# A change to a kernel

A Trainium2 kernel in raw Bass. Each change is traced through the code before it is run; then its result is given, and at the end why.

## The inputs

From the reference program:

~~~python
kernel_name = 'mk_prb_d1_jaxref_r8_8cc22e'
~~~

The reference program's inputs, by name, type and shape:

~~~text
L0_attn_x: float32 [32, 256, 128]
L0_attn_Wq: float32 [128, 128]
L0_attn_Wk: float32 [128, 128]
L0_attn_Wv: float32 [128, 256]
L0_attn_Wg: float32 [128, 256]
L0_attn_Wgk: float32 [128, 4]
L0_attn_bgk: float32 [4]
L0_attn_Wo: float32 [256, 128]
L0_attn_gnorm_w: float32 [64]
L0_ffn_gate_w: float32 [128, 8]
L0_ffn_w1: float32 [8, 128, 512]
L0_ffn_b1: float32 [8, 512]
L0_ffn_w2: float32 [8, 512, 128]
L0_ffn_b2: float32 [8, 128]
~~~

## The kernel

This version passes the check below. Parts that the changes do not touch are left out, as marked.

~~~python
from contextlib import ExitStack
import concourse.bass as bass
from concourse import mybir
ALU = mybir.AluOpType
ACT = mybir.ActivationFunctionType
AX = mybir.AxisListType
F32 = mybir.dt.float32
BF16 = mybir.dt.bfloat16
I32 = mybir.dt.int32
F32R = mybir.dt.float32r
P = 128
LN_EPS = 1e-5
RMS_EPS = 1e-5
GATE_NORM = 16.0
def turn(i, j, d, n):
    return i + (j + d) // n, (j + d) % n
def inside(i, j, d, n):
    return not isinstance(i, int) or 0 <= i * 2 + j + d < n
class Chain:
    def __init__(self, eng, sem, per_step):
        self.eng, self.sem, self.per_step = eng, sem, per_step
    def begin(self, step):
        self.base, self.n = step * self.per_step, 0
    def up(self, ins):
        ins.then_inc(self.sem, 1)
        self.n += 1
    def wait(self):
        self.eng.wait_ge(self.sem, self.base + self.n)
    def end(self):
        assert self.n == self.per_step
def build_layer(nc, x, Wq, Wk, Wv, Wg, Wgk, bgk, Wo, gnorm_w, gate_w, w1, b1, w2, b2, out):
    SEQS, SEQ, D = x.shape
    TOKENS = SEQS * SEQ
    TILES = TOKENS // P
    H = Wgk.shape[1]
# ... lines 36 to 38 left out
    EXP, _, FF = w1.shape
    FC = FF // P
    NL = EXP + H
    assert D == P and H * DK == P and SEQ == 2 * P and HV == 2 * P and FF == 4 * P
    GT = 4
# ... lines 44 to 47 left out
    LS = P // GT
    R = 8
    BLOCKS = TILES + EXP - 1
    TURNS = -(-BLOCKS // R)
# ... lines 52 to 58 stand in the diff
    TH = TILES * H
    KC = TE // P
# ... lines 61 to 68 stand in the diff
        def sb(name, shape, dt=F32):
            return ctx.enter_context(nc.sbuf_tensor(name, shape, dt))
        def ps(name, shape):
            return ctx.enter_context(nc.psum_tensor(name, shape, F32))
        def sem(name):
            return ctx.enter_context(nc.semaphore(name))
# ... lines 75 to 80 left out
        before = sb("before", [P, P], BF16)
# ... lines 82 to 86 left out
        ids = sb("ids", [P, TILES], I32)
# ... lines 88 to 99 left out
        wr_pad = sb("wr_pad", [P, LS])
        wo_raw = sb("wo_raw", [P, 2, D])
        wo_sb = sb("wo_sb", [P, 2, D])
        gn_col = sb("gn_col", [P, 1])
# ... lines 104 to 119 stand in the diff
        ex = sb("ex", [P, TILES, EXP])
        sumex = sb("sumex", [P, TILES])
# ... lines 122 to 137 left out
        nb_i = sb("nb_i", [EXP, P], I32)
        nb = sb("nb", [EXP, P], BF16)
        first_of = sb("first_of", [EXP, HT, EXP], BF16)
        up_to_e = sb("up_to_e", [EXP, EXP], BF16)
        ends = sb("ends", [P, EXP])
# ... lines 143 to 149 stand in the diff
        x_hi = [sb(f"x_hi{j}", [P, SEQ], F32R) for j in range(2)]
        x_lo = [sb(f"x_lo{j}", [P, SEQ], F32R) for j in range(2)]
        gcB = [sb(f"gcB{j}", [P, 2 * H, P]) for j in range(2)]
        E = [sb(f"E{j}", [P, 2, H * P]) for j in range(2)]
        qb = sb("qb", [P, 2, SEQ])
# ... lines 155 to 163 left out
        pr = sb("pr", [P, 2, H * P])
        sq = sb("sq", [P, 2, HV])
        ms = [sb(f"ms{j}", [P, 2 * H]) for j in range(2)]
        msn = [sb(f"msn{j}", [P, 2 * H]) for j in range(2)]
        rms = [sb(f"rms{j}", [P, 2 * H]) for j in range(2)]
# ... lines 169 to 182 stand in the diff
        psKS = ps("psKS", [P, 512])
        psA = ps("psA", [P, 2, 512])
        psO = ps("psO", [P, 512])
        psT = ps("psT", [P, 512])
        ps_terms = [psKS[:, 0:2 * HC], psT[:, P:P + 2 * HC]]
# ... lines 188 to 192 left out
        w_loaded = sem("w_loaded")
        gc_stored = [sem(f"gc_stored{a}") for a in range(2)]
# ... lines 195 to 201 stand in the diff
        dve_stats = sem("dve_stats")
        rstd_ready = sem("rstd_ready")
        xt_ps_ready = sem("xt_ps_ready")
        xT_copied = sem("xT_copied")
# ... lines 206 to 226 left out
        rows_made = sem("rows_made")
        blank_made = sem("blank_made")
# ... lines 229 to 231 left out
        band_made = sem("band_made")
        dve_late = sem("dve_late")
# ... lines 234 to 239 stand in the diff
        qk_ready = sem("qk_ready")
        vg_ready = sem("vg_ready")
# ... lines 242 to 262 left out
        res_ready = sem("res_ready")
# ... lines 264 to 266 left out
        sidx_ready = sem("sidx_ready")
        xgn_ready = sem("xgn_ready")
        xgT_ps_ready = sem("xgT_ps_ready")
        xgT_copied = sem("xgT_copied")
        w_copied = sem("w_copied")
# ... lines 272 to 282 stand in the diff
        ps_pair = [psA, psVG]
        block = ctx.enter_context(nc.Block(no_gpsimd_drain=True))
        @block.sync
        def _(sp):
            def load_x(g):
                sp.dma_start(x_all[:, g * GT:(g + 1) * GT, 0:D], x_t[:, g * GT:(g + 1) * GT, :]).then_inc(x_loaded[g], 16)
            for g in range(GROUPS - GT):
                load_x(g)
            sp.dma_start(bgk_bc[:], bgk.partition_broadcast(P)).then_inc(small_loaded, 16)
            for a in range(2):
                sp.dma_start(gn_col[a * DV:(a + 1) * DV, :], gnorm_w.rearrange("(d a) -> d a", a=1)).then_inc(small_loaded, 16)
            sp.dma_start(b1_rows[:], b1.rearrange("e (c f) -> (e c) f", f=P)).then_inc(small_loaded, 16)
            sp.dma_start(wo_raw[:], Wo.rearrange("(a p) d -> p a d", p=P)).then_inc(small_loaded, 16)
            for g in range(GROUPS - GT, GROUPS):
                load_x(g)
# ... lines 298 to 303 stand in the diff
                sp.wait_ge(act_decay, a * DECAY_N + 4)
                sp.dma_start(gc_rows[:, a, :], gcT[:, a, :]).then_inc(gc_stored[a], 16)
                sp.wait_ge(act_decay, a * DECAY_N + 5)
                sp.dma_start(eq_rows[:, a, :], eqT[:, a, :]).then_inc(eq_stored[a], 16)
            store_decays(0)
            sp.wait_ge(gc_stored[0], 16)
            def load_gc(i, j):
                s = i * 2 + j
                sp.dma_start(gcB[j][:].rearrange("p h t -> p (h t)"),
                             gc_dram[bass.ds(s * 2 * H, 2 * H), :].rearrange("r t -> (r t)").partition_broadcast(P)).then_inc(gcB_loaded[j], 16)
# ... lines 314 to 323 stand in the diff
            load_gc(0, 1)
            load_eq(0, 1)
            def step(i, j):
                s = i * 2 + j
# ... lines 328 to 393 stand in the diff
            def const(ins):
# ... lines 395 to 401 left out
            nc.gpsimd.memset(centre[:], 1.0 - 1.0 / D).then_inc(first_consts, 1)
            pool.wait_ge(first_consts, 4)
            nc.gpsimd.affine_select(out=centre[:], in_=centre[:], pattern=[[1, P]], compare_op=ALU.is_equal,
                                    fill=-1.0 / D, base=0, channel_multiplier=-1).then_inc(first_consts, 1)
            nc.gpsimd.memset(wr_pad[:], 0.0).then_inc(first_consts, 1)
# ... lines 407 to 413 stand in the diff
            const(nc.gpsimd.memset(neg_half_ident[:], -0.5))
# ... lines 415 to 437 left out
            const(nc.gpsimd.iota(ids[:], pattern=[[P, TILES]], base=0, channel_multiplier=1))
            const(nc.gpsimd.iota(rev_i[:], pattern=[[-1, EXP]], base=EXP, channel_multiplier=0))
# ... lines 440 to 446 stand in the diff
                pool.wait_ge(first_band, 1)
# ... lines 448 to 455 left out
            def rms_step(i, j):
                s = i * 2 + j
                pool.wait_ge(dve_ms, (s + 1) * MS_N)
                nc.gpsimd.tensor_tensor(rms[j][:], msn[j][:], neg_half[:, 0:2 * H], ALU.pow).then_inc(rms_ready, 1)
            def row_terms():
                pool.wait_ge(dve_stats, 2 * STATS_N)
# ... lines 462 to 478 stand in the diff
                if s >= 1:
                    if 2 <= s < SEQS:
                        pool.wait_ge(dve_on, s - 1)
                    if s == 1:
                        scale_logits()
                    rms_step(*divmod(s - 1, 2))
                if s == 2:
                    finish_band()
                if s == PLACE_FROM:
                    pool.wait_ge(dve_late, LATE)
# ... lines 489 to 515 stand in the diff
                for j in range(R):
                    scatter(i, j)
            for j in range(TAIL):
                scatter(TURNS - 1, j)
            for j in range(R):
                pool.wait_ge(scattered[j], (TURNS if j < TAIL else TURNS - 1) * 16)
        @block.tensor
        def _(pe):
            def transpose_x(g):
                pe.wait_ge(x_loaded[g], 16)
                if g >= 2:
                    pe.wait_ge(xT_copied, g - 1)
# ... lines 528 to 539 left out
            ps_lgT = [psO, psKS, psO, psO]
            ps_lg = [psT, psT, psT, psT]
            def logits(S):
                pe.wait_ge(xT_copied, (S + 1) * GT)
                if S == 0:
                    pe.wait_ge(wr_padded, 1)
                if S >= 2:
# ... lines 547 to 553 stand in the diff
                pe.wait_ge(lgT_copied, S + 1)
                if S >= 1:
                    pe.wait_ge(lg_copied, S)
                if S == 2:
# ... lines 558 to 563 left out
            def decay_sums(a):
# ... lines 565 to 570 left out
                nc.tensor.matmul(psT[:, 0:P], lnv[:].rearrange("p t h -> p (t h)"), neg_half_ident[:], start=False, stop=True).then_inc(pe_decay, 1)
# ... lines 572 to 715 left out
            def step(i, j, extra=None, ahead_of_outputs=None):
                first_keys(i, j)
                proj_qk(*turn(i, j, 1, 2))
                scores(i, j)
                project_out(*turn(i, j, -2, 2))
                if extra:
                    extra()
                proj_vg(*turn(i, j, 1, 2))
                state(i, j)
                if ahead_of_outputs:
# ... lines 726 to 732 stand in the diff
            transpose_x(0)
# ... lines 734 to 800 left out
            psY = [psA[:, 0, :], psA[:, 1, :]]
            def transpose_rows(i, j):
                b = i * R + j
                pe.wait_ge(xgn_ready, b + 1)
                if not (isinstance(i, int) and b < 2):
                    pe.wait_ge(xgT_copied, b - 1)
                nc.tensor.transpose(psXT[j % 2][:, 0:P], xgn[j % 4][:], ident[:]).then_inc(xgT_ps_ready, 1)
# ... lines 808 to 817 left out
            def layer2(i, j, e):
                b = i * R + j
                pe.wait_ge(gelu_done, b + 1)
# ... lines 821 to 827 stand in the diff
                                            start=(c == 0), stop=(c == FC - 1))
                last.then_inc(y_ready, 1)
            def expert_of(b):
                return pe.value_load(be[0:1, bass.ds(b, 1)], min_val=0, max_val=EXP - 1)
            def block_step(i, j):
                layer1(i, j)
                e = expert_of(i * R + j - 1)
# ... lines 835 to 841 stand in the diff
            pe.wait_ge(qe_ready, SEQS)
# ... lines 843 to 856 left out
            pe.wait_ge(res_ready, SEQS - 1)
# ... lines 858 to 869 left out
        def _(act):
# ... lines 871 to 873 left out
            act.dma_start(wk_sb[:], Wk).then_inc(proj_loaded, 16)
# ... lines 875 to 884 stand in the diff
                nc.scalar.copy(wr_pad[:, 0:NL], psVG[:, 1, 0:NL]).then_inc(wr_padded, 1)
            def w_high():
                act.wait_ge(w_centred, 1)
                nc.scalar.copy(w_hi[:, 0:2 * P], psQK[:, 0:2 * P]).then_inc(w_hi_ready, 1)
                nc.scalar.copy(w_hi[:, 2 * P:2 * P + HV], psVG[:, 0, 0:HV]).then_inc(w_hi_ready, 1)
                nc.scalar.activation(w_hi[:, 2 * P + HV:], psVG[:, 0, HV:2 * HV], ACT.Copy, scale=0.5).then_inc(w_hi_ready, 1)
            ps_lgT = [psO, psKS, psO, psO]
            def copy_lgT(S):
                act.wait_ge(lgT_ps_ready, S + 1)
                if S >= 2:
                    act.wait_ge(lg_ps_ready, S - 1)
                nc.scalar.copy(lgT[S % 2], ps_lgT[S][:]).then_inc(lgT_copied, 1)
            def copy_lg(S):
                act.wait_ge(lg_ps_ready, S + 1)
                n = GT * GT
                nc.scalar.copy(lg[:, S * n:(S + 1) * n, :].rearrange("p (g k) n -> p g k n", k=GT),
                               psT[:].rearrange("p (k g n) -> p g k n", g=GT, n=LS)[:, :, :, 0:NL]).then_inc(lg_copied, 1)
# ... lines 902 to 920 left out
            def copy_b1():
                act.wait_ge(pe_decay, 1)
                nc.scalar.copy(w1b[:, :, FF:FF + FC], psT[:, 3 * P:3 * P + EXP * FC].rearrange("p (e c) -> p e c", c=FC)).then_inc(b1_copied, 1)
# ... lines 924 to 927 left out
            def copy_qk(i, j):
# ... lines 929 to 933 left out
                if isinstance(i, int) and s in BY_HALVES:
                    for b in range(2):
                        nc.scalar.activation(qb[:, b, :], psQK[:, 0:SEQ], ACT.Identity, scale=qmask[:, b:b + 1])
                    nc.scalar.copy(kT, psQK[:, SEQ:2 * SEQ]).then_inc(qk_copied, 1)
                else:
                    nc.scalar.copy(qk_sb[:], psQK[:]).then_inc(qk_copied, 1)
            def tanh(i, j):
                s = i * 2 + j
                act.wait_ge(vg_ready, s + 1)
                if not (isinstance(i, int) and s == 0):
# ... lines 944 to 950 stand in the diff
                act.wait_ge(vg_ready, s + 1)
                if not (isinstance(i, int) and s < 2):
                    act.wait_ge(o_ready, s - 1)
                nc.scalar.copy(v_sb[j][:], psVG[:, :, 0:HV]).then_inc(v_copied, 1)
# ... lines 955 to 964 left out
            def square(i, j):
                s = i * 2 + j
                act.wait_ge(o_ready, s + 1)
                if not (isinstance(i, int) and s == 0):
                    act.wait_ge(dve_ms, (s - 1) * MS_N + 1)
                nc.scalar.activation(sq[:].rearrange("p k n -> p (k n)"), psO[:], ACT.Square).then_inc(sq_ready, 1)
            def copy_oT(i, j):
# ... lines 972 to 975 left out
                nc.scalar.copy(oT[:].rearrange("p a t -> p (a t)"), psT[:]).then_inc(oT_copied, 1)
            def copy_last_oT():
                act.wait_ge(oT_ps_ready, SEQS)
                act.wait_ge(wo_ready, SEQS - 1)
# ... lines 980 to 986 stand in the diff
                if inside(i, j, -1, SEQS):
                    square(*turn(i, j, -1, 2))
                if inside(i, j, -2, SEQS):
                    copy_oT(*turn(i, j, -2, 2))
                if inside(i, j, 1, SEQS):
                    exp_dec(*turn(i, j, 1, 2))
                    copy_qk(*turn(i, j, 1, 2))
                if aside:
                    aside()
                if inside(i, j, 1, SEQS):
                    tanh(*turn(i, j, 1, 2))
                    copy_v(*turn(i, j, 1, 2))
            copy_xT(0)
            pad_wr()
            act.wait_ge(xT_copied, 1)
# ... lines 1002 to 1083 left out
            def block_step(i, j):
                if not (isinstance(i, int) and i * R + j + 1 >= BLOCKS):
                    copy_rows(*turn(i, j, 1, R))
                gelu(i, j)
# ... lines 1088 to 1106 left out
        def _(dve):
# ... lines 1108 to 1113 left out
            def variances(a):
                half = slice(a * HT, (a + 1) * HT)
                c_stats.wait()
                c_stats.up(nc.vector.tensor_tensor(mdif[:, half], stats[:, half, 1], stats[:, half, 4], ALU.subtract))
                c_stats.up(nc.vector.scalar_tensor_tensor(vpe[:, half], stats[:, half, 2], D * LN_EPS, stats[:, half, 5], ALU.add, ALU.add))
                c_stats.wait()
                c_stats.up(nc.vector.scalar_tensor_tensor(msq[:, half], mdif[:, half], 0.25, mdif[:, half], ALU.mult, ALU.mult))
                c_stats.wait()
                c_stats.up(nc.vector.scalar_tensor_tensor(vpe[:, half], vpe[:, half], 1.0 / D, msq[:, half], ALU.mult, ALU.add))
                c_stats.up(nc.vector.tensor_tensor(msum[:, half], stats[:, half, 1], stats[:, half, 4], ALU.add))
                assert c_stats.n == (a + 1) * STATS_N
# ... lines 1125 to 1131 stand in the diff
                c.up(ins)
                if name:
                    assert ROUTE[name] == c.n, (name, c.n)
                c.wait()
# ... lines 1136 to 1139 left out
            def w_low():
                dve.wait_ge(w_hi_ready, 1)
                nc.vector.tensor_tensor(w_lo[:, 0:2 * P], psQK[:, 0:2 * P], w_hi[:, 0:2 * P].bitcast(F32), ALU.subtract).then_inc(w_split, 1)
                dve.wait_ge(w_hi_ready, 3)
                nc.vector.tensor_tensor(w_lo[:, 2 * P:2 * P + HV], psVG[:, 0, 0:HV], w_hi[:, 2 * P:2 * P + HV].bitcast(F32), ALU.subtract).then_inc(w_split, 1)
                nc.vector.scalar_tensor_tensor(w_lo[:, 2 * P + HV:], psVG[:, 0, HV:2 * HV], 0.5, w_hi[:, 2 * P + HV:].bitcast(F32), ALU.mult, ALU.subtract).then_inc(w_split, 1)
# ... lines 1146 to 1190 left out
            def read_slots():
                for n in range(2):
                    dve.wait_ge(slot_ready, n + 1)
                    half = slice(n * HT, (n + 1) * HT)
                    nc.vector.tensor_tensor(slot_f[:, half, :], psA[:, n, SEQ:2 * SEQ].rearrange("p (t e) -> p t e", e=EXP),
                                            onehot[:, half, :], ALU.mult).then_inc(slot_read, 1)
# ... lines 1197 to 1203 stand in the diff
                c_late.wait()
            def sum_exps():
# ... lines 1206 to 1216 stand in the diff
                    nc.vector.tensor_scalar(wo_sb[:, a, :], wo_raw[:, a, :], gn_col[:, 0:1], float(DV) ** 0.5, ALU.mult, ALU.mult).then_inc(wo_scaled, 1)
            def past_ends():
                late(nc.vector.tensor_tensor(isge[:], bc(iota_f[:, 0:BLOCKS].unsqueeze(2), [P, BLOCKS, EXP - 1]),
# ... lines 1220 to 1225 left out
            def mean_square(i, j):
# ... lines 1227 to 1230 left out
                c_ms.wait()
# ... lines 1232 to 1274 left out
            def normed(i, j):
# ... lines 1276 to 1280 left out
                nc.vector.tensor_tensor(on[:].rearrange("p k (h d) -> p (k h) d", d=DV), og[:].rearrange("p k (h d) -> p (k h) d", d=DV),
                                        bc(rms[j][:].unsqueeze(2), [P, 2 * H, DV]), ALU.mult).then_inc(dve_on, 1)
            def copy_state(i, j):
# ... lines 1284 to 1287 left out
                nc.vector.tensor_tensor(S_sb[:].rearrange("p (c n) -> p c n", c=2), bc(psKS[:, HV:HV + 2 * DV].unsqueeze(1), [P, 2, 2 * DV]),
                                        headmask[:].rearrange("p (c n) -> p c n", c=2), ALU.mult).then_inc(s_copied, 1)
            def make_gate(i, j):
# ... lines 1291 to 1293 left out
                nc.vector.scalar_tensor_tensor(gate[j][:], th[:], 1.0, psVG[:, :, HV:2 * HV], ALU.add, ALU.mult).then_inc(gate_ready, 1)
# ... lines 1295 to 1303 stand in the diff
                if inside(i, j, 0, SEQS):
                    make_gate(i, j)
                if inside(i, j, 2, SEQS):
                    split_lo(*turn(i, j, 2, 2))
                if inside(i, j, -1, SEQS):
                    mean_square(*turn(i, j, -1, 2))
                if aside:
                    aside()
                if inside(i, j, 0, SEQS):
                    probs(i, j)
                    decay_k(i, j)
                if behind_keys:
                    behind_keys()
                if inside(i, j, -1, SEQS):
                    gated(*turn(i, j, -1, 2))
                if inside(i, j, 1, SEQS):
                    scale_q(*turn(i, j, 1, 2))
                if inside(i, j, -1, SEQS):
                    normed(*turn(i, j, -1, 2))
                if inside(i, j, 0, SEQS):
                    copy_state(i, j)
                if read:
                    read()
                if inside(i, j, -2, SEQS):
                    residual(*turn(i, j, -2, 2))
                if behind:
                    behind()
# ... lines 1331 to 1384 left out
            step(1, 0, read=read_counts)
            step(1, 1, aside=sum_exps, read=read_totals, behind=expert_blocks)
            dve.wait_ge(act_decay, 2 * DECAY_N)
            step(2, 0, aside=weights, behind_keys=read_ends, behind=slots_to_positions)
# ... lines 1389 to 1395 stand in the diff
                for j in range(2):
# ... lines 1397 to 1403 stand in the diff
            def copy_w(i, j, e):
                b = i * R + j
                if isinstance(i, int) and b < 4:
# ... lines 1407 to 1430 stand in the diff
                if not (isinstance(i, int) and i * R + j + 3 >= BLOCKS):
# ... lines 1432 to 1438 stand in the diff
            make_gate(last, 1)
# ... lines 1440 to 1457 left out
            residual(last, 0)
# ... lines 1459 to 1469 stand in the diff
                    e = block_step(i, j, e)
# ... lines 1471 to 1486 stand in the diff
def kernel(**inputs):
# ... lines 1488 to 1493 left out
    for name in _INS:
        a = _np.ascontiguousarray(inputs[name])
        arrays[f"in_{name}_dram"] = a
        args.append(nc.dram_tensor(f"in_{name}_dram", a.shape, _mybir.dt.from_np(a.dtype), kind="ExternalInput").ap())
    shape = inputs["L0_attn_x"].shape
    args.append(nc.dram_tensor("out_0_dram", shape, _mybir.dt.float32, kind="ExternalOutput").ap())
# ... lines 1500 to 1502 left out
~~~

## The check

Each version is built for the chip and then run in the instruction-level simulator with its race detector on. The run must end, and the outputs must be finite and agree with the reference within bounds. A version can fail by a data race, a semaphore race, a deadlock, NaN or inf, wrong values, a read of memory that it has not written, or a refusal by the build. The simulator fills memory that was never written with NaN and refuses most reads of bytes that still belong to an earlier tile.

## Change 1, to the kernel above

~~~diff
--- before.py
+++ after.py
@@ -52,7 +52,9 @@
     TAIL = BLOCKS - (TURNS - 1) * R
     ROWS = TURNS * R
     XW = D + 4
-    CLEARS = 12
+    XR = XW + D
+    XH = XR // 2
+    CLEARS = 24
     BR = ROWS // CLEARS
     WB = FF + FC + D
     TE = TILES * EXP
@@ -61,8 +63,8 @@
     BAND = (2 * KC - 1) * P
     x_t = x.rearrange("s (k p) d -> p (s k) d", p=P)
     out_rows = out.rearrange("s n d -> (s n) d")
-    out_t = out.rearrange("s (k p) d -> p (s k) d", p=P)
-    sorted_dram = nc.dram_tensor("sorted_rows", [ROWS * P, XW], F32).ap()
+    sorted_dram = nc.dram_tensor("sorted_rows", [ROWS * P, XR], F32).ap()
+    half_rows = sorted_dram.rearrange("r (a c) -> (r a) c", a=2)
     gc_dram = nc.dram_tensor("decay_rows", [TH, P], F32).ap()
     eq_dram = nc.dram_tensor("decay_exp_rows", [TH, P], F32).ap()
     with ExitStack() as ctx:
@@ -104,16 +106,16 @@
         bgk_bc = sb("bgk_bc", [P, H])
         b1_rows = sb("b1_rows", [EXP * FC, P])
         w1b = sb("w1b", [P, EXP, WB])
-        xT_all = sb("xT_all", [P, SEQS, SEQ])
-        w2_sb = xT_all[:, 0:EXP * FC * D // SEQ, :].rearrange("p s n -> p (s n)").rearrange("p (e c d) -> p e c d", c=FC, d=D)
-        x_all = sb("x_all", [P, TILES, XW])
+        x_all = sb("x_all", [P, TILES, XR])
+        xT_all = x_all[:, :, XW:XR]
+        w2_sb = xT_all[:, 0:EXP * FC, :].rearrange("p (e c) d -> p e c d", c=FC)
         stats = sb("stats", [P, TILES, 6])
         msum = sb("msum", [P, TILES])
         neg_mean = sb("neg_mean", [P, TILES])
         mdif = sb("mdif", [P, TILES])
         msq = sb("msq", [P, TILES])
         vpe = sb("vpe", [P, TILES])
-        rstd = x_all[:, :, D + 2]
+        rstd = x_all[:, :, D]
         lg = sb("lg", [P, TILES, NL])
         lmax = sb("lmax", [P, TILES])
         d_all = sb("d_all", [P, TILES, EXP])
@@ -143,7 +145,9 @@
         slot_f = sb("slot_f", [P, TILES, EXP])
         pos = sb("pos", [P, TILES])
         pos_i = sb("pos_i", [P, TILES], I32)
-        blank = sb("blank", [P, BR, XW])
+        half_f = sb("half_f", [P, 2, TILES - WHOLE])
+        half_i = sb("half_i", [P, 2, TILES - WHOLE], I32)
+        blank = sb("blank", [P, BR, XR])
         isge = sb("isge", [P, BLOCKS, EXP - 1])
         be_f = sb("be_f", [P, BLOCKS])
         be = sb("be", [P, BLOCKS], I32)
@@ -169,14 +173,13 @@
         og = sb("og", [P, 2, HV])
         on = sb("on", [P, 2, HV])
         oT = sb("oT", [P, 4, P])
-        res = [sb(f"res{j}", [P, 2, D]) for j in range(2)]
         sidx = [sb(f"sidx{j}", [P, 1], I32) for j in range(R)]
-        xg = [sb(f"xg{j}", [P, XW]) for j in range(R)]
+        xg = [sb(f"xg{j}", [P, XR]) for j in range(R)]
         xgn = [sb(f"xgn{j}", [P, D]) for j in range(4)]
         xgT = [sb(f"xgT{j}", [P, P]) for j in range(2)]
         wbuf = [t[:].rearrange("p k n -> p (k n)")[:, 0:WB] for t in (gcB[0], gcB[1], E[0], E[1])]
         hid = [t[:].rearrange("p k (c n) -> p (k c) n", n=P) for t in (v_sb[0], th)]
-        yb = [sb(f"yb{j}", [P, D]) for j in range(2)]
+        yb = [pr[:].rearrange("p r n -> p (r n)")[:, j * D:(j + 1) * D] for j in range(R)]
         yw = [sb(f"yw{j}", [P, D]) for j in range(R)]
         psQK = ps("psQK", [P, 512])
         psVG = ps("psVG", [P, 2, 512])
@@ -195,7 +198,6 @@
         eq_stored = [sem(f"eq_stored{a}") for a in range(2)]
         eqB_loaded = [sem(f"eqB_loaded{j}") for j in range(2)]
         gcB_loaded = [sem(f"gcB_loaded{j}") for j in range(2)]
-        res_stored = [sem(f"res_stored{j}") for j in range(2)]
         xg_loaded = [sem(f"xg_loaded{j}") for j in range(R)]
         scattered = [sem(f"scattered{j}") for j in range(R)]
         pool_consts = sem("pool_consts")
@@ -234,6 +236,9 @@
         wo_scaled = sem("wo_scaled")
         sort_cleared = sem("sort_cleared")
         placed = sem("placed")
+        placed_low = sem("placed_low")
+        res_placed = sem("res_placed")
+        xr_loaded = sem("xr_loaded")
         w_split = sem("w_split")
         hi_ready = sem("hi_ready")
         lo_ready = sem("lo_ready")
@@ -272,11 +277,12 @@
         h_ready = sem("h_ready")
         gelu_done = sem("gelu_done")
         y_ready = sem("y_ready")
-        dve_y = sem("dve_y")
+        y_taken = sem("y_taken")
+        y_out = sem("y_out")
         STATS_N = HT + 5
         DECAY_N = 6
         W_LOADS = 1 + EXP * (1 + FC)
-        MS_N, Y_N = 2, 2
+        MS_N = 2
         LAST = SEQS - 1
         BY_HALVES = (0, 1, LAST)
         HEADS_IN_TURN = (2, 3, 0, 1)
@@ -298,6 +304,9 @@
             cleared = sorted_dram.rearrange("(p a n) c -> p a n c", p=P, n=BR)
             def clear(k):
                 sp.dma_start(cleared[:, k:k + 1, :, :].rearrange("p a n c -> p (a n) c"), blank[:]).then_inc(sort_cleared, 16)
+            sp.wait_ge(blank_made, 2)
+            for k in range(5):
+                clear(k)
             gc_rows = gc_dram.rearrange("(a p) t -> p a t", p=P)
             eq_rows = eq_dram.rearrange("(a p) t -> p a t", p=P)
             def store_decays(a):
@@ -314,10 +323,6 @@
             def load_eq(i, j):
                 s = i * 2 + j
                 sp.dma_start(eqB[j][:], eq_dram[bass.ds((s * 2 + 1) * H, H), :].unsqueeze(1).to_broadcast([H, DK, P])).then_inc(eqB_loaded[j], 16)
-            def store_res(i, j):
-                s = i * 2 + j
-                sp.wait_ge(res_ready, s + 1)
-                sp.dma_start(out_t[:, bass.ds(s * 2, 2), :], res[j][:]).then_inc(res_stored[j], 16)
             load_gc(0, 0)
             sp.wait_ge(eq_stored[0], 16)
             load_eq(0, 0)
@@ -328,66 +333,62 @@
                 if inside(i, j, 2, SEQS):
                     sp.wait_ge(qe_ready, s + 1)
                     load_eq(i + 1, j)
-                if inside(i, j, -3, SEQS):
-                    store_res(*turn(i, j, -3, 2))
                 if inside(i, j, 2, SEQS):
                     sp.wait_ge(e_ready, s + 1)
                     load_gc(i + 1, j)
-            sp.wait_ge(blank_made, 2)
             step(0, 0)
-            clear(0)
-            clear(1)
+            for k in range(5, 8):
+                clear(k)
             step(0, 1)
             store_decays(1)
-            clear(2)
-            clear(3)
+            for k in range(8, 11):
+                clear(k)
             step(1, 0)
-            sp.dma_start(w1b[:, :, FF + FC:WB], b2.partition_broadcast(P)).then_inc(w_loaded, 16)
+            for k in range(11, 15):
+                clear(k)
             step(1, 1)
             sp.wait_ge(gc_stored[1], 16)
             sp.wait_ge(eq_stored[1], 16)
-            for j in range(2):
-                for k in range(4):
-                    clear(4 + j * 4 + k)
-                step(2, j)
+            for k in range(15, 19):
+                clear(k)
+            step(2, 0)
+            for k in range(19, CLEARS):
+                clear(k)
+            step(2, 1)
+            sp.dma_start(w1b[:, :, FF + FC:WB], b2.partition_broadcast(P)).then_inc(w_loaded, 16)
             with sp.Fori(3, 3 + EXP // 2) as i:
                 for j in range(2):
                     step(i, j)
                     e = bass.ds((i - 3) * 2 + j, 1)
                     sp.dma_start(w1b[:, e, 0:FF], w1[e, :, :].rearrange("e d f -> d e f")).then_inc(w_loaded, 16)
-            with sp.Fori(3 + EXP // 2, SEQS // 4 + 1) as i:
+            with sp.Fori(3 + EXP // 2, W2_FROM) as i:
                 for j in range(2):
                     step(i, j)
-            sp.wait_ge(hi_ready, EXP * FC * D // SEQ)
-            sp.wait_ge(lo_ready, EXP * FC * D // SEQ)
-            with sp.Fori(SEQS // 4 + 1, SEQS // 4 + 1 + EXP // 2) as i:
+            sp.wait_ge(placed_low, EXP * FC * 16)
+            with sp.Fori(W2_FROM, W2_FROM + EXP // 2) as i:
                 for j in range(2):
                     step(i, j)
-                    e = bass.ds((i - SEQS // 4 - 1) * 2 + j, 1)
+                    e = bass.ds((i - W2_FROM) * 2 + j, 1)
                     for c in range(FC):
                         sp.dma_start(w2_sb[:, e, c, :], w2[e, c * P:(c + 1) * P, :].rearrange("e f d -> f e d")).then_inc(w_loaded, 16)
-            with sp.Fori(SEQS // 4 + 1 + EXP // 2, SEQS // 2 - 1) as i:
+            with sp.Fori(W2_FROM + EXP // 2, SEQS // 2 - 1) as i:
                 for j in range(2):
                     step(i, j)
             def load_block(i, j):
                 b = i * R + j
-                if not (isinstance(i, int) and i == 0):
-                    sp.wait_ge(dve_y, (b - R + 1) * Y_N)
+                sp.wait_ge(y_out, b - R + 1)
                 sp.dma_start(xg[j][:], sorted_dram[bass.ds(b * P, P), :]).then_inc(xg_loaded[j], 16)
-            sp.wait_ge(placed, TILES * 16)
+            sp.wait_ge(placed, (TILES - EXP * FC) * 16)
             for j in range(R):
-                load_block(0, j)
-            for s in range(SEQS - 2, SEQS + 1):
-                step(s // 2, s % 2)
-            for s in range(SEQS - 2, SEQS):
-                store_res(s // 2, s % 2)
+                sp.dma_start(xg[j][:, 0:XH], sorted_dram[j * P:(j + 1) * P, 0:XH]).then_inc(xg_loaded[j], 16)
+            sp.wait_ge(res_placed, (TILES - WHOLE) * 16)
+            for j in range(R):
+                sp.dma_start(xg[j][:, XH:XR], sorted_dram[j * P:(j + 1) * P, XH:XR]).then_inc(xr_loaded, 16)
             with sp.Fori(1, TURNS - 1) as i:
                 for j in range(R):
                     load_block(i, j)
             for j in range(TAIL):
                 load_block(TURNS - 1, j)
-            for j in range(2):
-                sp.wait_ge(res_stored[j], SEQS // 2 * 16)
         @block.gpsimd
         def _(pool):
             c = [0]
@@ -407,7 +408,7 @@
             nc.gpsimd.memset(one_col[:], 1.0).then_inc(first_consts, 1)
             nc.gpsimd.memset(blank[:], 0.0).then_inc(blank_made, 1)
             pool.wait_ge(blank_made, 1)
-            nc.gpsimd.memset(blank[:, :, D + 1:D + 2], float(TOKENS)).then_inc(blank_made, 1)
+            nc.gpsimd.memset(blank[:, :, D + 3:D + 4], float(TOKENS)).then_inc(blank_made, 1)
             const(nc.gpsimd.iota(band_i[:], pattern=[[1, BAND]], base=-(KC - 1) * P + BAND, channel_multiplier=-1))
             const(nc.gpsimd.memset(upto[:], 1.0 / GATE_NORM))
             const(nc.gpsimd.memset(sixteenth[:], 1.0 / GATE_NORM))
@@ -440,7 +441,7 @@
             pool.wait_ge(pool_consts, c[0])
             const(nc.gpsimd.tensor_copy(iota_f[:], iota_i[:]))
             assert c[0] == POOL_CONSTS
-            nc.gpsimd.tensor_copy(x_all[:, :, D + 1], ids[:]).then_inc(rows_made, 1)
+            nc.gpsimd.tensor_copy(x_all[:, :, D + 3], ids[:]).then_inc(rows_made, 1)
             pool.wait_ge(proj_loaded, 4 * 16)
             nc.gpsimd.tensor_scalar(wq_sb[:], wq_sb[:], float(DK) ** -0.5, None, ALU.mult).then_inc(wq_scaled, 1)
             def finish_band():
@@ -462,17 +463,27 @@
                 pool.wait_ge(rstd_ready, 2)
                 nc.gpsimd.tensor_scalar(neg_mean[:], msum[:], -0.5, None, ALU.mult).then_inc(rows_made, 1)
                 pool.wait_ge(rows_made, 2)
-                nc.gpsimd.tensor_tensor(x_all[:, :, D + 3], neg_mean[:], rstd[:], ALU.mult).then_inc(rows_made, 1)
+                nc.gpsimd.tensor_tensor(x_all[:, :, D + 1], neg_mean[:], rstd[:], ALU.mult).then_inc(rows_made, 1)
             def scale_logits():
                 pool.wait_ge(dve_route, ROUTE["onehot"])
                 nc.gpsimd.tensor_tensor(d_all[:], d_all[:], rstd[:].unsqueeze(2).to_broadcast([P, TILES, EXP]), ALU.mult).then_inc(logits_scaled, 1)
             def place_rows(t):
                 pool.sem_inc(tick, 1)
-                nc.gpsimd.indirect_dma_start(out=sorted_dram, out_offset=bass.IndirectOffsetOnAxis(ap=pos_i[:, t:t + 1], axis=0),
-                                             in_=x_all[:, t, :], in_offset=None).then_inc(placed, 16)
+                if t < WHOLE:
+                    pool.wait_ge(res_ready, t // 2 + 1)
+                    nc.gpsimd.indirect_dma_start(out=sorted_dram, out_offset=bass.IndirectOffsetOnAxis(ap=pos_i[:, t:t + 1], axis=0),
+                                                 in_=x_all[:, t, :], in_offset=None).then_inc(placed_low if t < EXP * FC else placed, 16)
+                else:
+                    pool.wait_ge(dve_late, LATE + 6)
+                    nc.gpsimd.indirect_dma_start(out=half_rows, out_offset=bass.IndirectOffsetOnAxis(ap=half_i[:, 0, t - WHOLE:t - WHOLE + 1], axis=0),
+                                                 in_=x_all[:, t, 0:XH], in_offset=None).then_inc(placed, 16)
+            def place_res(t):
+                pool.wait_ge(res_ready, t // 2 + 1)
+                nc.gpsimd.indirect_dma_start(out=half_rows, out_offset=bass.IndirectOffsetOnAxis(ap=half_i[:, 1, t - WHOLE:t - WHOLE + 1], axis=0),
+                                             in_=x_all[:, t, XH:XR], in_offset=None).then_inc(res_placed, 16)
             def step(s):
-                t = placed_by(s - 1)
-                n = placed_by(s) - t
+                tiles = placed_in(s)
+                n = len(tiles)
                 if s == 0:
                     mask_dec(0, 0)
                     row_terms()
@@ -489,27 +500,29 @@
                     pool.wait_ge(rows_made, 3)
                     pool.wait_ge(sort_cleared, CLEARS * 16)
                 if n:
-                    place_rows(t)
+                    place_rows(tiles[0])
                 if n == 3:
-                    place_rows(t + 1)
+                    place_rows(tiles[1])
                 if s + 1 < SEQS:
                     if s >= 2:
                         pool.wait_ge(dve_on, s)
                     mask_dec(*divmod(s + 1, 2))
                 if n:
-                    place_rows(t + n - 1)
-            assert placed_by(SEQS) == TILES
+                    place_rows(tiles[-1])
+                if s * 2 - 6 >= WHOLE:
+                    place_res(s * 2 - 6)
+                    place_res(s * 2 - 5)
+            assert sorted(t for s in range(SEQS + 1) for t in placed_in(s)) == list(range(TILES))
             for s in range(SEQS + 1):
                 step(s)
+            for t in range(SEQS * 2 - 4, TILES):
+                place_res(t)
             def scatter(i, j):
                 b = i * R + j
-                pool.wait_ge(dve_y, (b + 1) * Y_N)
                 pool.wait_ge(sidx_ready, b + 1)
+                pool.wait_ge(y_out, b + 1)
                 nc.gpsimd.indirect_dma_start(out=out_rows, out_offset=bass.IndirectOffsetOnAxis(ap=sidx[j][:], axis=0),
-                                             in_=yw[j][:], in_offset=None, bounds_check=TOKENS - 1, oob_is_err=False,
-                                             compute_op=ALU.add).then_inc(scattered[j], 16)
-            for j in range(2):
-                pool.wait_ge(res_stored[j], SEQS // 2 * 16)
+                                             in_=yw[j][:], in_offset=None, bounds_check=TOKENS - 1, oob_is_err=False).then_inc(scattered[j], 16)
             for j in range(R):
                 scatter(0, j)
             for i in range(1, TURNS - 1):
@@ -547,7 +560,7 @@
                     pe.wait_ge(lgT_copied, S)
                 for q in range(GT):
                     g = S * GT + q
-                    last = nc.tensor.matmul(ps_lgT[S][q * LS:(q + 1) * LS, :], wr_pad[:], xT_flat[:, g * GT * P:(g + 1) * GT * P],
+                    last = nc.tensor.matmul(ps_lgT[S][q * LS:(q + 1) * LS, :].rearrange("p (k n) -> p k n", n=P), wr_pad[:], xT_all[:, g * GT:(g + 1) * GT, :],
                                             start=True, stop=True)
                 last.then_inc(lgT_ps_ready, 1)
             def logits_back(S):
@@ -726,7 +739,6 @@
                     ahead_of_outputs()
                 outputs(i, j)
                 transpose_on(*turn(i, j, -1, 2))
-            xT_flat = xT_all[:].rearrange("p s n -> p (s n)")
             pe.wait_ge(first_consts, 3)
             for a in range(8):
                 nc.tensor.matmul(psT[:, 0:P], ident[:], ident[:], start=True, stop=True)
@@ -821,7 +833,7 @@
                 if isinstance(i, int) and b < 2:
                     pe.wait_ge(p_ready, SEQS * 2)
                 else:
-                    pe.wait_ge(dve_y, (b - 2) * Y_N + 1)
+                    pe.wait_ge(y_taken, b - 1)
                 for c in range(FC):
                     last = nc.tensor.matmul(psY[j % 2][:, 0:D], hid[j % 2][:, c, :],
                                             w2_sb[:, bass.ds(e, 1), c, :].rearrange("p a d -> p (a d)"),
@@ -835,7 +847,7 @@
                 if not (isinstance(i, int) and i * R + j + 1 >= BLOCKS):
                     transpose_rows(*turn(i, j, 1, R))
                 layer2(*turn(i, j, -1, R), e)
-            pe.wait_ge(dve_late, LATE + 3)
+            pe.wait_ge(dve_late, LATE + 6)
             pe.wait_ge(w_loaded, W_LOADS * 16)
             first_keys(last, 1)
             scores_by_halves(last, 1)
@@ -875,10 +887,9 @@
             act.dma_start(wvg_sb[:, 0:HV], Wv).then_inc(proj_loaded, 16)
             act.dma_start(wvg_sb[:, HV:2 * HV], Wg).then_inc(proj_loaded, 16)
             act.preload_act_table_set("natural_log_exp_and_others")
-            xT_flat = xT_all[:].rearrange("p s n -> p (s n)")
             def copy_xT(g):
                 act.wait_ge(xt_ps_ready, g + 1)
-                nc.scalar.copy(xT_flat[:, g * GT * P:(g + 1) * GT * P], psA[:, g % 2, :]).then_inc(xT_copied, 1)
+                nc.scalar.copy(xT_all[:, g * GT:(g + 1) * GT, :], psA[:, g % 2, :].rearrange("p (k n) -> p k n", n=P)).then_inc(xT_copied, 1)
             def pad_wr():
                 act.wait_ge(wr_centred, 1)
                 act.wait_ge(first_consts, 6)
@@ -944,7 +955,7 @@
                     act.wait_ge(gate_ready, s)
                 for k in range(2):
                     last = nc.scalar.activation(th[:, k, :], psVG[:, k, HV:2 * HV], ACT.Tanh,
-                                                scale=x_all[:, bass.ds(s * 2 + k, 1), D + 2:D + 3].rearrange("p a d -> p (a d)"))
+                                                scale=x_all[:, bass.ds(s * 2 + k, 1), D:D + 1].rearrange("p a d -> p (a d)"))
                 last.then_inc(th_ready, 1)
             def copy_v(i, j):
                 s = i * 2 + j
@@ -980,7 +991,7 @@
                 nc.scalar.copy(oT[:].rearrange("p a t -> p (a t)"), psO[:]).then_inc(oT_copied, 1)
             def split_hi(i, j):
                 s = i * 2 + j
-                nc.scalar.copy(x_hi[j][:], xT_all[:, bass.ds(s, 1), :].rearrange("p a n -> p (a n)")).then_inc(hi_ready, 1)
+                nc.scalar.copy(x_hi[j][:].rearrange("p (k n) -> p k n", n=P), xT_all[:, bass.ds(s * 2, 2), :]).then_inc(hi_ready, 1)
             def step(i, j, aside=None):
                 if inside(i, j, 2, SEQS):
                     split_hi(*turn(i, j, 2, 2))
@@ -1125,7 +1136,7 @@
             def split_lo(i, j):
                 s = i * 2 + j
                 dve.wait_ge(hi_ready, s + 1)
-                nc.vector.tensor_tensor(x_lo[j][:], xT_all[:, bass.ds(s, 1), :].rearrange("p a n -> p (a n)"), x_hi[j][:].bitcast(F32), ALU.subtract).then_inc(lo_ready, 1)
+                nc.vector.tensor_tensor(x_lo[j][:].rearrange("p (k n) -> p k n", n=P), xT_all[:, bass.ds(s * 2, 2), :], x_hi[j][:].bitcast(F32).rearrange("p (k n) -> p k n", n=P), ALU.subtract).then_inc(lo_ready, 1)
             c = Chain(dve, dve_route, 0)
             c.begin(0)
             def then(ins, name=None):
@@ -1197,7 +1208,7 @@
             def positions():
                 dve.wait_ge(slot_read, 2)
                 then(nc.vector.tensor_reduce(pos[:], slot_f[:], AX.X, ALU.add), "all")
-            c_late = Chain(dve, dve_late, LATE + 3)
+            c_late = Chain(dve, dve_late, LATE + 6)
             c_late.begin(0)
             def late(ins):
                 c_late.up(ins)
@@ -1206,11 +1217,15 @@
                 dve.wait_ge(ex_ready, 1)
                 late(nc.vector.tensor_reduce(sumex[:], ex[:], AX.X, ALU.add))
             def weights():
-                late(nc.vector.reciprocal(x_all[:, :, D], sumex[:]))
+                late(nc.vector.reciprocal(x_all[:, :, D + 2], sumex[:]))
             def slots_to_positions():
                 read_slots()
                 positions()
                 late(nc.vector.tensor_copy(pos_i[:], pos[:]))
+            def half_positions():
+                for a in range(2):
+                    late(nc.vector.tensor_scalar(half_f[:, a, :], pos[:, WHOLE:TILES], 2.0, float(a), ALU.mult, ALU.add))
+                late(nc.vector.tensor_copy(half_i[:], half_f[:]))
             def scale_wo():
                 dve.wait_ge(small_loaded, SMALL * 16)
                 for a in range(2):
@@ -1295,9 +1310,7 @@
             def residual(i, j):
                 s = i * 2 + j
                 dve.wait_ge(wo_ready, s + 1)
-                if not (isinstance(i, int) and s < 2):
-                    dve.wait_ge(res_stored[j], i * 16)
-                nc.vector.tensor_tensor(res[j][:], psT[:, 0:2 * D].rearrange("p (k d) -> p k d", d=D), x_all[:, bass.ds(s * 2, 2), 0:D],
+                nc.vector.tensor_tensor(x_all[:, bass.ds(s * 2, 2), XW:XR], psT[:, 0:2 * D].rearrange("p (k d) -> p k d", d=D), x_all[:, bass.ds(s * 2, 2), 0:D],
                                         ALU.add).then_inc(res_ready, 1)
             def step(i, j, aside=None, behind_keys=None, read=None, behind=None):
                 s = i * 2 + j
@@ -1389,7 +1402,7 @@
             step(2, 1, aside=past_ends)
             step(3, 0, aside=count_past)
             step(3, 1, aside=block_experts)
-            step(4, 0)
+            step(4, 0, behind=half_positions)
             step(4, 1)
             c_late.end()
             with dve.Fori(5, SEQS // 2 - 1) as i:
@@ -1397,7 +1410,6 @@
                     step(i, j)
             last = SEQS // 2 - 1
             step(last, 0)
-            c_y = Chain(dve, dve_y, Y_N)
             psY = [psA[:, 0, :], psA[:, 1, :]]
             def expert_of(i, j):
                 return dve.value_load(be[0:1, bass.ds(i * R + j, 1)], min_val=0, max_val=EXP - 1)
@@ -1407,24 +1419,29 @@
                     dve.wait_ge(*[(e_ready, SEQS - 1), (e_ready, SEQS), (p_ready, SEQS * 2 - 2), (p_ready, SEQS * 2)][b])
                 else:
                     dve.wait_ge(gelu_done, b - 3)
+                    dve.wait_ge(y_taken, b - 3)
                 nc.vector.tensor_copy(wbuf[j % 4], w1b[:, bass.ds(e, 1), :].rearrange("p a n -> p (a n)")).then_inc(w_copied, 1)
             def norm_rows(i, j):
                 b = i * R + j
                 dve.wait_ge(xg_loaded[j], (i + 1) * 16)
                 if not (isinstance(i, int) and b < 4):
                     dve.wait_ge(xgT_ps_ready, b - 3)
-                nc.vector.tensor_scalar(xgn[j % 4][:], xg[j][:, 0:D], xg[j][:, D + 2:D + 3], xg[j][:, D + 3:D + 4], ALU.mult, ALU.add).then_inc(xgn_ready, 1)
+                nc.vector.tensor_scalar(xgn[j % 4][:], xg[j][:, 0:D], xg[j][:, D:D + 1], xg[j][:, D + 1:D + 2], ALU.mult, ALU.add).then_inc(xgn_ready, 1)
+            def take(i, j):
+                b = i * R + j
+                dve.wait_ge(y_ready, b + 1)
+                if not (isinstance(i, int) and i == 0):
+                    dve.wait_ge(y_out, b - R + 1)
+                nc.vector.tensor_tensor(yb[j], psY[j % 2][:, 0:D], wbuf[j % 4][:, FF + FC:WB], ALU.add).then_inc(y_taken, 1)
             def weigh(i, j):
                 b = i * R + j
-                c_y.begin(b)
+                if isinstance(i, int) and i == 0:
+                    dve.wait_ge(xr_loaded, R * 16)
                 if not (isinstance(i, int) and i == 0):
                     dve.wait_ge(scattered[j], i * 16)
-                nc.vector.tensor_copy(sidx[j][:], xg[j][:, D + 1:D + 2]).then_inc(sidx_ready, 1)
-                dve.wait_ge(y_ready, b + 1)
-                c_y.up(nc.vector.tensor_tensor(yb[j % 2][:], psY[j % 2][:, 0:D], wbuf[j % 4][:, FF + FC:WB], ALU.add))
-                c_y.wait()
-                c_y.up(nc.vector.tensor_scalar(yw[j][:], yb[j % 2][:], xg[j][:, D:D + 1], None, ALU.mult))
-                c_y.end()
+                nc.vector.tensor_copy(sidx[j][:], xg[j][:, D + 3:D + 4]).then_inc(sidx_ready, 1)
+                dve.wait_ge(y_taken, b + 1)
+                nc.vector.scalar_tensor_tensor(yw[j][:], yb[j], xg[j][:, D + 2:D + 3], xg[j][:, XW:XR], ALU.mult, ALU.add).then_inc(y_out, 1)
             def block_step(i, j, e):
                 if not (isinstance(i, int) and i * R + j + 3 >= BLOCKS):
                     copy_w(*turn(i, j, 3, R), e)
@@ -1432,7 +1449,9 @@
                     norm_rows(*turn(i, j, 3, R))
                 if j + 1 < R and not (isinstance(i, int) and i * R + j + 4 >= BLOCKS):
                     e = expert_of(*turn(i, j, 4, R))
-                weigh(i, j)
+                take(i, j)
+                if not (isinstance(i, int) and i == 0):
+                    weigh(*turn(i, j, -1, R))
                 return e
             dve.wait_ge(w_loaded, W_LOADS * 16)
             e0, e1 = expert_of(0, 0), expert_of(0, 1)
@@ -1459,11 +1478,14 @@
             norm_rows(0, 3)
             copy_w(0, 3, e)
             e = expert_of(0, 4)
-            weigh(0, 0)
+            take(0, 0)
             residual(last, 1)
-            e = block_step(0, 1, e)
-            for j in range(2, R):
+            done = 0
+            for j in range(1, R):
                 e = block_step(0, j, e)
+                while done < WEIGHED_BY[j]:
+                    weigh(0, done)
+                    done += 1
             with dve.Fori(1, TURNS - 1) as i:
                 e = expert_of(*turn(i, 0, 3, R))
                 for j in range(R):
@@ -1471,16 +1493,32 @@
             e = expert_of(TURNS - 1, 3)
             for j in range(TAIL):
                 e = block_step(TURNS - 1, j, e)
+            weigh(TURNS - 1, TAIL - 1)
 POOL_CONSTS = 27
 LATE = 3
 SMALL = 5
 SLOTS_AT = 4
 PLACE_FROM, PLACE_TO = 5, 29
+WHOLE = 54
+W2_FROM = 10
+WEIGHED_BY = [0, 0, 0, 0, 1, 3, 5, 7]
 def placed_by(s):
     n = 0
     for k in range(PLACE_FROM, min(s, PLACE_TO) + 1):
         n += 3 if k % 2 == 0 or k in (PLACE_FROM, PLACE_TO) else 2
     return n
+def placed_in(s):
+    whole, part = 0, WHOLE
+    for k in range(PLACE_FROM, s + 1):
+        tiles = []
+        for _ in range(placed_by(k) - placed_by(k - 1)):
+            if whole < min(WHOLE, (k - 2) * 2):
+                tiles.append(whole)
+                whole += 1
+            else:
+                tiles.append(part)
+                part += 1
+    return tiles if s >= PLACE_FROM else []
 ROUTE = {"az0": 4, "g0": 5, "gdiff0": 7, "az1": 15, "g1": 16, "onehot": 21, "gdiff1": 23, "count": 24, "nb": 27, "all": 29}
 _INS = ["L0_attn_x", "L0_attn_Wq", "L0_attn_Wk", "L0_attn_Wv", "L0_attn_Wg", "L0_attn_Wgk", "L0_attn_bgk", "L0_attn_Wo",
         "L0_attn_gnorm_w", "L0_ffn_gate_w", "L0_ffn_w1", "L0_ffn_b1", "L0_ffn_w2", "L0_ffn_b2"]
~~~

### Trace

1. The hunks in order.
- Constants: rows widen from XW=132 to XR=260, XH=130, CLEARS=24. `out_t` goes and `half_rows` appears.
- SBUF: `xT_all` becomes columns 132..259 of `x_all`, with `w2_sb` inside it. `half_f`/`half_i` are new, `res` is gone, `xg` is wider, `yb` is a view of `pr`.
- Semaphores: `res_stored` and `dve_y` go. `placed_low`, `res_placed`, `xr_loaded`, `y_taken`, `y_out` come.
- SP: clears move, stores of `res` go, the w2 wait changes, first-turn loads split in halves.
- Pool: columns are permuted, placement uses `placed_in`, `place_res` is new, scatter no longer accumulates.
- PE/ACT: `xT_flat` is replaced by 3-D views; waits are renamed.
- DVE: residual writes `x_all`, `half_positions` is new, `weigh` splits into `take` and `weigh`.

2. Sizes. `placed_by` gives 3+3 at k=5 and 29, 12 evens of 3, 11 odds of 2: 64, so TILES=64 and SEQS=32. Two `gn_col` halves of DV fill 128 rows, so DV=64 and H=4. EXP=8 fits R=8, with BLOCKS=71, TURNS=9, TAIL=7, ROWS=72, BR=3. EXP*FC=32. `pr` holds 2*512=1024 columns, eight `yb` of 128. Per partition, old `x_all`+`xT_all` is 33792+32768=66560, and new is 64*260*4=66560. The rest nets -48 (`blank`), -2048, +4096, -1024, +160: about 1.1 KiB of growth.

3. Columns. Writers: x in 0:D, `rstd` at D, Pool's product at D+1, reciprocal at D+2, ids at D+3. `norm_rows` reads D and D+1, `tanh` reads D, `weigh` reads D+2 and D+3, and blank's TOKENS mark is at D+3. Cut at 130, the first half holds exactly what normalising needs. Omitted lines might still name an old column; nothing printed does.

4. Are xT bytes overwritten too early? `residual(s)` writes tiles 2s, 2s+1 in DVE step s+2. `split_lo(s)` ran in step s-2 after `wait_ge(hi_ready, s + 1)`, covering ACT's read. The logits matmuls precede the `wo_ready` matmul on PE, and matmuls complete in program order. Closed by `dve.wait_ge(wo_ready, s + 1)`.

5. `placed_in` by hand. k=5: 0,1,2. k=6: 3,4,5. k=7: 6,7. k=8: 8-10. k=9: 11,12. k=10: 13-15. k=11: 16,17. k=12: limit 20, so 18,19 and part 54. k=18: 30,31,57. k=28: 50,51,62. k=29: limit 54, so 52,53,63. All 64 appear once; the assertion holds.

6. Can Pool stall on `res_ready`? At step k a whole tile is below 2(k-2), needing at most residual(k-3), done in DVE step k-1. Pool's own `rms_step(k-1)` has already waited for mean_square(k-1), which DVE issues in step k, behind that residual. No cycle.

7. SP waits `placed_low` >= 512 before i=10. Tiles 0..31 finish at Pool step 18, and SP has by then loaded decays through s=21. Progress is assured. Does w2 overwrite a row still being placed? The 32 DMAs counted are exactly tiles 0..31, and their full count means they finished. The loops 3-7, 7-10, 10-14, 14-15 cover s=6..29; steps 30 and 31 would load nothing.

8. Clears: 5+3+3+4+4+5=24, so `CLEARS * 16` is met. They need `blank_made` 2, made early by Pool. SP's last group follows step(2,0), whose `qe_ready`/`e_ready` 5 does not need Pool step 5 to finish. Shapes 128*24*3=9216 and [128,3,260] match.

9. Half indices: `late` adds 3, so 3+3+3=LATE+6=9, matching `c_late.end()`. `late` waits after each, covering `half_f` before `half_i`. Values stay under 18432, exact in fp32. `half_rows` is [18432,130], so row 2*pos+a is correct. They are made in DVE step 8, first used at Pool step 12.

10. Counts into the block phase. `placed` gets 32 DMAs = 512 = (64-32)*16. `res_placed`: 54..59 in steps 30-32, 60..63 after, 10 DMAs = 160. First-half loads read columns 0:130 while `place_res` writes 130:260: can these race? The bytes are disjoint. A detector taking an indirect write as the whole tensor would object, though concurrent row placements already share that tensor.

11. Is there a cycle through the second half? `weigh(0,0)` needs `xr_loaded` 128, needing residual(31). DVE issues `take(0, 0)`, then `residual(last, 1)`, and weighs first after block_step(0,4). Up to there, blocks 4..7 are normalised from already loaded halves. block_step(0,5) wants xg_loaded[0]=32, hence y_out 1, given. j=6 needs y_out 2 with 3 done; j=7 needs 3 with 3 done; (1,0) needs 4 with 7 done. Middle b: norm of b+3 needs b-4, while b-1 are weighed. It holds.

12. `weigh(*turn(1,0,-1,8))` is block 7 with a scattered wait of 0. The skipped `xr_loaded` wait was met earlier on DVE. The final `weigh(8,6)` completes 71; scattered totals are 9 for j<7 and 8 for j=7.

13. Reuse. `wbuf[b%4]`: `dve.wait_ge(y_taken, b - 3)` means take(b-4) is done. psY: PE waits y_taken b-1, take(b-2). `yb[j]`: y_out b-7. `yw`/`sidx`: `scattered[j]`. `xg[j]` reload: y_out b-R+1. The Trainium skill's vector engine page says a same-engine read-after-write needs a semaphore; weigh's read of `yb` has `wait_ge(y_taken, b + 1)`.

14. Does `yb[0]` overwrite `pr` while outputs(last,1) reads it? take(0,0) waits y_ready from layer2(0,0), later on PE if outputs precede. That tail is left out; `normed(last,1)` and the last residual need those outputs, so the early order is likely.

15. Scatter: each token has one sorted row, blanks carry 8192 > bounds 8191 and are dropped, and yw = yb*gate + residual. Plain writes therefore replace the accumulation, and the skill's DMA warning on repeated indices does not bite. Removing the `res_stored` waits removes only the ordering of stores that no longer exist.

16. Legality: stt has two SBUF inputs starting at partition 0. The matmul output is 4*128=512 columns in one bank, and views [P,4,128] match. `w2_sb`'s size-1 merge was already non-contiguous.

17. Weighing: no fault appears. The riskiest new access is w2 landing in placed rows, closed by `sp.wait_ge(placed_low, EXP * FC * 16)`; next is `yb` in `pr`, partly resting on omitted PE order. A pass is expected.

Verdict before the run: it passes the check (chance of passing: 84 in 100).

### Result

The version passed the check. It also gave the right result on a Trainium2 chip.

## Why change 1 passed

A near version failed with a semaphore race:

~~~text
SemaphoreRace: SP (I-460) increments semaphore 132:xg_loaded4 from 16 to 32 and is not ordered after DVE (I-7780)'s wait for it >= 16, which can be met by SP (I-451) (incremented it to 16) and also by this update: on hardware the wait may pass after either.
~~~

From that version to this one (the hunks that bear on the fault; 4 others are left out):

~~~diff
--- before.py
+++ after.py
@@ -239,4 +239,5 @@
         placed_low = sem("placed_low")
         res_placed = sem("res_placed")
+        xr_loaded = sem("xr_loaded")
         w_split = sem("w_split")
         hi_ready = sem("hi_ready")
@@ -377,5 +384,5 @@
             sp.wait_ge(res_placed, (TILES - WHOLE) * 16)
             for j in range(R):
-                sp.dma_start(xg[j][:, XH:XR], sorted_dram[j * P:(j + 1) * P, XH:XR]).then_inc(xg_loaded[j], 16)
+                sp.dma_start(xg[j][:, XH:XR], sorted_dram[j * P:(j + 1) * P, XH:XR]).then_inc(xr_loaded, 16)
             with sp.Fori(1, TURNS - 1) as i:
                 for j in range(R):
@@ -1417,5 +1424,5 @@
             def norm_rows(i, j):
                 b = i * R + j
-                dve.wait_ge(xg_loaded[j], 16 if isinstance(i, int) and i == 0 else (i + 2) * 16)
+                dve.wait_ge(xg_loaded[j], (i + 1) * 16)
                 if not (isinstance(i, int) and b < 4):
                     dve.wait_ge(xgT_ps_ready, b - 3)
@@ -1429,5 +1436,6 @@
             def weigh(i, j):
                 b = i * R + j
-                dve.wait_ge(xg_loaded[j], (i + 2) * 16)
+                if isinstance(i, int) and i == 0:
+                    dve.wait_ge(xr_loaded, R * 16)
                 if not (isinstance(i, int) and i == 0):
                     dve.wait_ge(scattered[j], i * 16)
~~~

The place that could most easily have broken is the first turn, where each `xg[j]` is filled by two DMAs. SP issues the second after `sp.wait_ge(res_placed, (TILES - WHOLE) * 16)`. That wait reaches back to DVE's `residual(last, 1)`, which follows `norm_rows` of blocks 0 to 3 but precedes that of blocks 4 to 7.

In the near version both halves incremented `xg_loaded[j]`, while `norm_rows` waited for 16. The message names this case: SP (I-460) raises `xg_loaded4` from 16 to 32, unordered after DVE (I-7780)'s wait for >= 16, which SP (I-451) can also meet. I-451 is likely the `0:XH` load and I-460 the `XH:XR` load. The Trainium skill's DMA page gives the hardware reason: two DMAs in flight on one semaphore can fill a count before the first has fully landed.

Here the second half ends in `.then_inc(xr_loaded, 16)`. The only wait on it is `dve.wait_ge(xr_loaded, R * 16)`. That is 8 × 16 = 128, the sum of all eight loads, so no partial mixture meets it.

`xg_loaded[j]` then gets one increment of 16 per turn, matching `(i + 1) * 16`. Its next increment stands behind `sp.wait_ge(y_out, b - R + 1)`. That count comes from `weigh` of the old block, which DVE issues after that block's `norm_rows` wait. The rule rests on the message and the DMA page.

The trace in hindsight. Step 11 came nearest: it ties each reload to `y_out`. It also gives the wait as `xr_loaded` 128, the total. No step asks whether both first-turn halves may share a semaphore, or says why `xr_loaded` must be awaited at its total. Step 10 tests only the bytes.

One false count, step 11: "j=7 needs 3 with 3 done". `WEIGHED_BY[6]` is 5, so five blocks are weighed before j=7. The conclusion stands.

Step 2 takes EXP=8 as a fit. Step 14 rests on PE order that is left out. The passes settle that step 10's disjoint halves draw no objection from the detector, that step 14's reuse of `pr` is accepted, and that step 16's operands build.

To carry over. When one buffer's load is split into two DMAs and nothing orders the second behind the reader's wait for the first or behind the first's completion, check that no wait on a shared semaphore asks for less than the sum of both; otherwise the second part needs a semaphore of its own, awaited at its full total.
